# A change to a kernel

A Trainium2 kernel in Tile for eight cores. Each change is traced through the code before it is run; then its result is given, and at the end why.

## The inputs

From the reference program:

~~~python
kernel_name = 'mk_seq_preln_d1_jaxref_r8_de9815'
~~~

The reference program's inputs, by name, type and shape, before any split over the cores:

~~~text
L0_attn_x: bfloat16 [16, 512, 128]
L0_attn_wq: bfloat16 [128, 128]
L0_attn_wk: bfloat16 [128, 128]
L0_attn_wv: bfloat16 [128, 128]
L0_attn_wo: bfloat16 [128, 128]
L0_attn_gn_w: bfloat16 [128]
L0_attn_gn_b: bfloat16 [128]
L0_ffn_router_w: bfloat16 [128, 8]
L0_ffn_w1: bfloat16 [8, 128, 128]
L0_ffn_w2: bfloat16 [8, 128, 128]
L0_ffn_shared_gate_up: bfloat16 [128, 256]
L0_ffn_shared_down: bfloat16 [128, 128]
L0_ffn_shared_gate_w: bfloat16 [128, 1]
~~~

## The kernel

This version passes the check below.

~~~python
import numpy as np
import ml_dtypes
import concourse.bass as bass
from concourse import mybir
from concourse.libnrt import (
    PhysicalAddress,
    get_dma_mask_from_physical,
    logical_to_physical_core_id,
)
BF = mybir.dt.bfloat16
F32 = mybir.dt.float32
ALU = mybir.AluOpType
AF = mybir.ActivationFunctionType
EPS = 1e-5
def input_shard_spec():
    return {"L0_attn_x": (("core_a", "core_b", "hbm"), None, None)}
def _tables():
    lo, hi = np.log(1.0 - 0.999), np.log(1.0 - 0.9)
    gam = 1.0 - np.exp(np.linspace(lo, hi, 16))
    p = np.arange(128)
    ident = np.eye(128)
    mask = (np.arange(32)[None, :] >= (p % 32)[:, None]).astype(np.float64)
    scan = np.zeros((128, 32, 16))
    same = (((p % 32) // 8)[:, None] == (np.arange(32) // 8)[None, :]).astype(np.float64)
    scan[:, :, 1:] = same[:, :, None]
    tok = np.arange(16)[None, :] * 32 + (p % 32)[:, None]
    dv = np.zeros((128, 16, 4, 8))
    for r in range(4):
        g = gam[(p // 32) * 4 + r]
        dv[:, :, r, :] = (g[:, None] ** (256.0 - tok))[:, :, None]
    dy = gam[p // 8][:, None] ** (np.arange(512)[None, :] - 256.0)
    c16 = np.concatenate(
        [ident, mask, scan.reshape(128, 512), dv.reshape(128, 512), dy], axis=1
    ).astype(ml_dtypes.bfloat16)
    ones = (p[:, None] // 8 == p[None, :] // 8) / 8.0
    rmask = ((p // 8) % 4)[:, None] == np.arange(4)[None, :]
    c32 = np.concatenate([ones, rmask], axis=1).astype(np.float32)
    return c16, c32
def kernel(tc, ins, outs):
    nc = tc.nc
    out = outs[0]
    x = ins["L0_attn_x"]
    c16, c32 = _tables()
    k16 = nc.inline_tensor(c16, name="k16")
    k32 = nc.inline_tensor(c32, name="k32")
    with (
        tc.sbuf_pool(name="cst", bufs=1) as cp,
        tc.sbuf_pool(name="sb", bufs=1) as sp,
        tc.sbuf_pool(name="rot", bufs=3) as rp,
        tc.psum_pool(name="ps", bufs=1) as pp,
    ):
        def big(name):
            return pp.tile([128, 1024], F32, name=name, tag="big", bufs=2)
        def one(name, dt=F32):
            return pp.tile([128, 512], dt, name=name, tag="one", bufs=4)
        xs = [cp.tile([128, 512], BF, name=f"xs{s}") for s in range(2)]
        for s in range(2):
            nc.sync.dma_start(out=xs[s][:], in_=x[s].rearrange("(p c) d -> p (c d)", c=4))
        K = cp.tile([128, c16.shape[1]], BF, name="K")
        nc.scalar.dma_start(out=K[:, 0:128], in_=k16[:, 0:128])
        wraw = cp.tile([128, 4, 128], BF, name="wraw")
        for i, n in enumerate(("wq", "wk", "wv", "wo")):
            nc.gpsimd.dma_start(out=wraw[:, i, :], in_=ins["L0_attn_" + n][:, :])
        nc.sync.dma_start(out=K[:, 128:], in_=k16[:, 128:])
        K2 = cp.tile([128, 132], F32, name="K2")
        nc.scalar.dma_start(out=K2[:], in_=k32[:, :])
        ident = K[:, 0:128]
        cmask = K[:, 128:160]
        smask = K[:, 160:672]
        dv = K[:, 672:1184]
        dy = K[:, 1184:1696]
        bones = K2[:, 0:128]
        gnw = cp.tile([128, 2], BF, name="gnw")
        nc.scalar.dma_start(out=gnw[:, 0:1], in_=ins["L0_attn_gn_w"][:].unsqueeze(1))
        nc.scalar.dma_start(out=gnw[:, 1:2], in_=ins["L0_attn_gn_b"][:].unsqueeze(1))
        rw = cp.tile([128, 9], BF, name="rw")
        nc.scalar.dma_start(out=rw[:, 0:8], in_=ins["L0_ffn_router_w"][:, :])
        nc.scalar.dma_start(out=rw[:, 8:9], in_=ins["L0_ffn_shared_gate_w"][:, :])
        w1 = cp.tile([128, 10, 128], BF, name="w1")
        nc.sync.dma_start(out=w1[:, 0:8, :], in_=ins["L0_ffn_w1"][:].rearrange("e d f -> d e f"))
        nc.sync.dma_start(
            out=w1[:, 8:10, :],
            in_=ins["L0_ffn_shared_gate_up"][:].rearrange("d (t f) -> d t f", t=2),
        )
        w2 = cp.tile([128, 9, 128], BF, name="w2")
        nc.sync.dma_start(out=w2[:, 0:8, :], in_=ins["L0_ffn_w2"][:].rearrange("e f d -> f e d"))
        nc.sync.dma_start(out=w2[:, 8, :], in_=ins["L0_ffn_shared_down"][:, :])
        gnf = cp.tile([128, 2], F32, name="gnf")
        nc.vector.tensor_copy(gnf[:], gnw[:])
        wps = one("wps", BF)
        for i in range(4):
            nc.tensor.transpose(wps[:, 128 * i : 128 * i + 128], wraw[:, i, :], ident)
        wT = cp.tile([128, 512], BF, name="wT")
        nc.vector.tensor_copy(wT[:], wps[:])
        wkv = wT[:, 128:384].rearrange("p (t g c) -> p g t c", t=2, g=4)
        vpad = [cp.tile([128, 16, 4, 32], BF, name=f"vpad{s}") for s in range(2)]
        for s in range(2):
            nc.gpsimd.memset(vpad[s][:], 0.0)
        nhalf = cp.tile([128, 4], F32, name="nhalf")
        nc.gpsimd.memset(nhalf[:], -0.5)
        def rsqrt(dst, src):
            nc.gpsimd.tensor_scalar(out=dst, in0=src, scalar1=EPS, scalar2=None, op0=ALU.add)
            nc.gpsimd.tensor_tensor(out=dst, in0=dst, in1=nhalf[:, 0 : dst.shape[1]], op=ALU.pow)
        def layernorm(src, dst, nm):
            st = sp.tile([128, 4, 6], F32, name=f"st{nm}")
            mv = sp.tile([128, 4, 2], F32, name=f"mv{nm}")
            for k in range(4):
                nc.vector.bn_stats(st[:, k, :], src[:, 128 * k : 128 * k + 128])
                nc.vector.bn_aggr(mv[:, k, :], st[:, k, :])
            rs = sp.tile([128, 4], F32, name=f"rs{nm}")
            rsqrt(rs[:], mv[:, :, 1])
            for k in range(4):
                nc.vector.tensor_scalar(
                    out=dst[:, 128 * k : 128 * k + 128],
                    in0=src[:, 128 * k : 128 * k + 128],
                    scalar1=mv[:, k, 0:1],
                    scalar2=rs[:, k : k + 1],
                    op0=ALU.subtract,
                    op1=ALU.mult,
                )
        st8 = [dict() for _ in range(2)]
        def a_ln(s):
            d = st8[s]
            xn = sp.tile([128, 512], BF, name=f"xn{s}")
            layernorm(xs[s], xn, f"a{s}")
            tp = one(f"tp{s}", BF)
            for k in range(4):
                nc.tensor.transpose(tp[:, 128 * k : 128 * k + 128], xn[:, 128 * k : 128 * k + 128], ident)
            xnT = sp.tile([128, 512], BF, name=f"xnT{s}")
            nc.scalar.activation(
                out=xnT[:].rearrange("c (p k) -> c k p", k=4),
                in_=tp[:].rearrange("c (k p) -> c k p", k=4),
                func=AF.Copy,
            )
            d["xnT"] = xnT
        def a_proj(s):
            d = st8[s]
            xnT = d["xnT"]
            q = one(f"q{s}")
            nc.tensor.matmul(q[:], lhsT=wT[:, 0:128], rhs=xnT[:], start=True, stop=True)
            k = one(f"k{s}")
            nc.tensor.matmul(k[:], lhsT=wT[:, 128:256], rhs=xnT[:], start=True, stop=True)
            qT = sp.tile([128, 512], BF, name=f"qT{s}")
            nc.scalar.activation(out=qT[:], in_=q[:], func=AF.Copy)
            kT = sp.tile([128, 512], BF, name=f"kT{s}")
            nc.scalar.activation(out=kT[:], in_=k[:], func=AF.Copy)
            qb = sp.tile([128, 4, 512], BF, name=f"qb{s}")
            for r in range(4):
                eng = nc.vector if r < 2 else nc.gpsimd
                eng.tensor_scalar(
                    out=qb[:, r, :], in0=qT[:], scalar1=K2[:, 128 + r : 129 + r], scalar2=None, op0=ALU.mult
                )
            kv = big(f"kv{s}")
            for c in range(16):
                for g in range(4):
                    nc.tensor.matmul(
                        kv[32 * g : 32 * g + 32, 64 * c : 64 * c + 64],
                        lhsT=xnT[:, 32 * c : 32 * c + 32],
                        rhs=wkv[:, g],
                        start=True,
                        stop=True,
                    )
            kt = sp.tile([128, 16, 32], BF, name=f"kt{s}")
            kvv = kv[:].rearrange("p (c t e) -> p c t e", t=2, e=32)
            nc.scalar.activation(out=kt[:], in_=kvv[:, :, 0, :], func=AF.Copy)
            vd = vpad_diag(vpad[s])
            nc.vector.tensor_tensor(
                out=vd,
                in0=kvv[:, :, 1, :].rearrange("p c (r e) -> p c r e", r=4),
                in1=dv.rearrange("p (c r e) -> p c r e", c=16, r=4),
                op=ALU.mult,
            )
            d.update(qT=qT, kT=kT, qb=qb, kt=kt)
        def vpad_diag(v):
            a = v[:].rearrange("p c r e -> p c (r e)")
            n = a.copy()
            return bass.AP(n.tensor, n.offset, [list(n.ap[0]), [128, 16], [40, 4], [1, 8]])
        def a_state(s):
            d = st8[s]
            kt = d["kt"]
            A = one(f"A{s}")
            for c in range(16):
                slot = (c + 1) % 16
                for g in range(4):
                    P = slice(32 * g, 32 * g + 32)
                    nc.tensor.matmul(
                        A[P].rearrange("p (v b) -> p v b", b=16)[:, :, slot],
                        lhsT=kt[P, c, :],
                        rhs=vpad_diag(vpad[s])[P, c],
                        start=True,
                        stop=True,
                    )
            U = sp.tile([128, 512], BF, name=f"U{s}")
            nc.vector.tensor_tensor_scan(
                out=U[:], data0=A[:], data1=smask, initial=0.0, op0=ALU.add, op1=ALU.mult
            )
            d["U"] = U
        def a_score(s):
            d = st8[s]
            kT, qb = d["kT"], d["qb"]
            pm = sp.tile([128, 16, 4, 32], BF, name=f"pm{s}")
            for h in range(2):
                S = big(f"S{s}{h}")
                for c in range(8):
                    cc = 8 * h + c
                    for g in range(4):
                        P = slice(32 * g, 32 * g + 32)
                        nc.tensor.matmul(
                            S[P, 128 * c : 128 * c + 128],
                            lhsT=kT[P, 32 * cc : 32 * cc + 32],
                            rhs=qb[P, :, 32 * cc : 32 * cc + 32],
                            start=True,
                            stop=True,
                        )
                nc.vector.tensor_tensor(
                    out=pm[:, 8 * h : 8 * h + 8].rearrange("p c r i -> p (c r) i"),
                    in0=S[:].rearrange("p (a i) -> p a i", i=32),
                    in1=cmask.unsqueeze(1).to_broadcast([128, 32, 32]),
                    op=ALU.mult,
                )
            d["pm"] = pm
        def a_y(s):
            d = st8[s]
            pm, U, qT = d["pm"], d["U"], d["qT"]
            y = one(f"y{s}")
            Uv = U[:].rearrange("p (v b) -> p v b", b=16)
            for c in range(16):
                T = slice(32 * c, 32 * c + 32)
                if c:
                    for g in range(4):
                        P = slice(32 * g, 32 * g + 32)
                        nc.tensor.matmul(y[P, T], lhsT=Uv[P, :, c], rhs=qT[P, T], start=True, stop=False)
                for r in range(4):
                    for g in range(4):
                        P = slice(32 * g, 32 * g + 32)
                        nc.tensor.matmul(
                            y[P, T],
                            lhsT=vpad[s][P, c, r, :],
                            rhs=pm[P, c, r, :],
                            start=(c == 0 and r == 0),
                            stop=(r == 3),
                        )
            yd = sp.tile([128, 512], BF, name=f"yd{s}")
            sq = sp.tile([128, 512], BF, name=f"ysq{s}")
            stt = sp.tile([128, 6], F32, name=f"yst{s}")
            nc.vector.tensor_tensor(out=yd[:], in0=y[:], in1=dy, op=ALU.mult)
            nc.vector.bn_stats(stt[:], yd[:])
            mv = sp.tile([128, 3], F32, name=f"ymv{s}")
            nc.vector.bn_aggr(mv[:, 0:2], stt[:])
            nc.vector.tensor_tensor(out=mv[:, 2:3], in0=mv[:, 0:1], in1=mv[:, 0:1], op=ALU.mult)
            gp = one(f"gp{s}")
            nc.tensor.matmul(gp[:, 0:3], lhsT=bones, rhs=mv[:], start=True, stop=True)
            gs = sp.tile([128, 3], F32, name=f"gs{s}")
            nc.vector.tensor_copy(gs[:], gp[:, 0:3])
            g2 = sp.tile([128, 4], F32, name=f"g2{s}")
            nc.vector.tensor_tensor(out=g2[:, 0:1], in0=gs[:, 1:2], in1=gs[:, 2:3], op=ALU.add)
            nc.vector.tensor_tensor(out=g2[:, 1:2], in0=gs[:, 0:1], in1=gs[:, 0:1], op=ALU.mult)
            nc.vector.tensor_tensor(out=g2[:, 0:1], in0=g2[:, 0:1], in1=g2[:, 1:2], op=ALU.subtract)
            rsqrt(g2[:, 2:3], g2[:, 0:1])
            ab = sp.tile([128, 2], F32, name=f"ab{s}")
            nc.vector.tensor_tensor(out=ab[:, 0:1], in0=g2[:, 2:3], in1=gnf[:, 0:1], op=ALU.mult)
            nc.vector.tensor_tensor(out=g2[:, 3:4], in0=gs[:, 0:1], in1=ab[:, 0:1], op=ALU.mult)
            nc.vector.tensor_tensor(out=ab[:, 1:2], in0=gnf[:, 1:2], in1=g2[:, 3:4], op=ALU.subtract)
            yn = sp.tile([128, 512], BF, name=f"yn{s}")
            nc.vector.tensor_scalar(
                out=yn[:], in0=yd[:], scalar1=ab[:, 0:1], scalar2=ab[:, 1:2], op0=ALU.mult, op1=ALU.add
            )
            x2p = one(f"x2p{s}")
            nc.tensor.matmul(x2p[:], lhsT=ident, rhs=xs[s][:], start=True, stop=False)
            ynv = yn[:].rearrange("c (p k) -> c k p", k=4)
            for k in range(4):
                nc.tensor.matmul(
                    x2p[:, 128 * k : 128 * k + 128], lhsT=ynv[:, k, :], rhs=wT[:, 384:512], start=False, stop=(k == 3)
                )
            x2 = sp.tile([128, 512], BF, name=f"x2{s}")
            nc.scalar.activation(out=x2[:], in_=x2p[:], func=AF.Copy)
            d["x2"] = x2
        def f_ln(s):
            d = st8[s]
            x2 = d["x2"]
            xn = sp.tile([128, 512], BF, name=f"xf{s}")
            layernorm(x2, xn, f"f{s}")
            tp = one(f"tf{s}", BF)
            for k in range(4):
                nc.tensor.transpose(tp[:, 128 * k : 128 * k + 128], xn[:, 128 * k : 128 * k + 128], ident)
            xT = sp.tile([128, 512], BF, name=f"xfT{s}")
            nc.scalar.activation(out=xT[:], in_=tp[:], func=AF.Copy)
            d["xfT"] = xT
        def f_route(s):
            d = st8[s]
            xT = d["xfT"]
            lp = one(f"lp{s}")
            for k in range(4):
                nc.tensor.matmul(
                    lp[:, 9 * k : 9 * k + 9], lhsT=xT[:, 128 * k : 128 * k + 128], rhs=rw[:], start=True, stop=True
                )
            z = sp.tile([128, 4, 9], F32, name=f"z{s}")
            nc.vector.tensor_copy(z[:].rearrange("p a b -> p (a b)"), lp[:, 0:36])
            m8 = sp.tile([128, 4, 8], F32, name=f"m8{s}")
            for k in range(4):
                nc.vector.max(m8[:, k, :], z[:, k, 0:8])
            sel = sp.tile([128, 4, 8], F32, name=f"sel{s}")
            nc.vector.tensor_tensor(
                out=sel[:], in0=z[:, :, 0:8], in1=m8[:, :, 1:2].to_broadcast([128, 4, 8]), op=ALU.is_ge
            )
            nc.vector.tensor_tensor(
                out=z[:, :, 0:8], in0=z[:, :, 0:8], in1=m8[:, :, 0:1].to_broadcast([128, 4, 8]), op=ALU.subtract
            )
            t = sp.tile([128, 4, 9], F32, name=f"t{s}")
            nc.scalar.activation(out=t[:], in_=z[:], func=AF.Tanh, scale=0.5)
            den = sp.tile([128, 4, 8], F32, name=f"den{s}")
            nc.vector.tensor_scalar(
                out=den[:], in0=t[:, :, 0:8], scalar1=-0.5, scalar2=0.5, op0=ALU.mult, op1=ALU.add
            )
            nc.vector.reciprocal(den[:], den[:])
            nc.vector.tensor_scalar(out=den[:], in0=den[:], scalar1=-1.0, scalar2=None, op0=ALU.add)
            sm = sp.tile([128, 4], F32, name=f"sm{s}")
            nc.vector.tensor_reduce(out=sm[:], in_=den[:], axis=mybir.AxisListType.X, op=ALU.add)
            nc.vector.reciprocal(sm[:], sm[:])
            nc.vector.tensor_tensor(out=den[:], in0=den[:], in1=sel[:], op=ALU.mult)
            cw = sp.tile([128, 4, 9], BF, name=f"cw{s}")
            nc.vector.tensor_tensor(
                out=cw[:, :, 0:8], in0=den[:], in1=sm[:].unsqueeze(2).to_broadcast([128, 4, 8]), op=ALU.mult
            )
            nc.vector.tensor_scalar(
                out=cw[:, :, 8:9], in0=t[:, :, 8:9], scalar1=0.5, scalar2=0.5, op0=ALU.mult, op1=ALU.add
            )
            d["cw"] = cw
        def f_moe(s):
            d = st8[s]
            xT, cw, x2 = d["xfT"], d["cw"], d["x2"]
            op = one(f"op{s}")
            nc.tensor.matmul(op[:], lhsT=ident, rhs=x2[:], start=True, stop=False)
            for u in range(5):
                hp = big(f"hp{s}{u}")
                for i in range(2):
                    nc.tensor.matmul(
                        hp[:, 512 * i : 512 * i + 512], lhsT=w1[:, 2 * u + i, :], rhs=xT[:], start=True, stop=True
                    )
                h = rp.tile([128, 1024], BF, name=f"h{s}{u}", tag="h")
                if u < 4:
                    nc.scalar.activation(out=h[:], in_=hp[:], func=AF.Silu)
                else:
                    nc.scalar.activation(out=h[:, 0:512], in_=hp[:, 0:512], func=AF.Silu)
                    nc.vector.tensor_tensor(out=h[:, 0:512], in0=hp[:, 512:1024], in1=h[:, 0:512], op=ALU.mult)
                for i in range(2 if u < 4 else 1):
                    e = 2 * u + i
                    cb = one(f"cb{s}{e}")
                    for k in range(4):
                        nc.tensor.matmul(
                            cb[:, 128 * k : 128 * k + 128],
                            lhsT=cw[:, k, e : e + 1].to_broadcast([128, 128]),
                            rhs=ident,
                            start=True,
                            stop=True,
                        )
                    hc = rp.tile([128, 512], BF, name=f"hc{s}{e}", tag="hc")
                    nc.vector.tensor_tensor(
                        out=hc[:], in0=cb[:], in1=h[:, 512 * i : 512 * i + 512], op=ALU.mult
                    )
                    for k in range(4):
                        nc.tensor.matmul(
                            op[:, 128 * k : 128 * k + 128],
                            lhsT=hc[:, 128 * k : 128 * k + 128],
                            rhs=w2[:, e, :],
                            start=False,
                            stop=(e == 8 and k == 3),
                        )
            o = cp.tile([128, 512], BF, name=f"o{s}")
            nc.scalar.activation(out=o[:], in_=op[:], func=AF.Copy)
            d["o"] = o
        for f in (a_ln, a_proj, a_state, a_score, a_y, f_ln, f_route, f_moe):
            for s in range(2):
                f(s)
        recv = cp.tile([128, 8, 2, 512], BF, name="recv")
        ov = out[:].rearrange("(r s) (p c) d -> p r s (c d)", s=2, c=4)
        with tc.collective(replica_groups=[list(range(8))], shared_outs=[recv[:]], sems=2) as cc:
            total = [0, 0]
            for arm in tc.SwitchCoreId([mybir.EngineType.Pool, mybir.EngineType.SP]):
                r = arm.logical % 8
                if r:
                    dst = logical_to_physical_core_id(arm.logical - r, arm.node_id_4)
                    pa = PhysicalAddress.from_phys(dst, node_id=arm.node_id_4)
                    mask = get_dma_mask_from_physical(arm.pa.phys, dst)
                    for s in range(2):
                        cc.remote_dma(
                            recv[:, r, s, :],
                            st8[s]["o"][:],
                            remote_sem=cc.sems[s],
                            pid=pa.pnc,
                            routing_id=pa.rid,
                            dma_engine_mask=mask,
                        )
                else:
                    cc.wait_entry_barrier(synchronizes=[recv[:]])
                    inc = 0
                    for k in range(1, 8):
                        src = logical_to_physical_core_id(arm.logical + k, arm.node_id_4)
                        inc += bin(get_dma_mask_from_physical(src, arm.pa.phys)).count("1")
                    for s in range(2):
                        nc.sync.dma_start(out=ov[:, 0, s], in_=st8[s]["o"][:])
                        cc.wait_inc(cc.sems[s], inc, acquire=[recv[:, :, s, :]])
                        nc.sync.dma_start(out=ov[:, 1:8, s], in_=recv[:, 1:8, s, :])
~~~

## The check

Each version is built for the chip and then run in the instruction-level simulator with its race detector on. The run must end, and the outputs must be finite and agree with the reference within bounds. A version can fail by a data race, a semaphore race, a deadlock, NaN or inf, wrong values, a read of memory that it has not written, or a refusal by the build. The simulator fills memory that was never written with NaN and refuses most reads of bytes that still belong to an earlier tile. Tile gives a tile its slot at its first write; tiles of one tag take their slots in the order in which the code first writes them, while other ready work may be reordered; a deadlock over slots is found when the kernel is built.

## Change 1, to the kernel above

~~~diff
--- before.py
+++ after.py
@@ -19,22 +19,19 @@
     gam = 1.0 - np.exp(np.linspace(lo, hi, 16))
     p = np.arange(128)
     ident = np.eye(128)
-    mask = (np.arange(32)[None, :] >= (p % 32)[:, None]).astype(np.float64)
-    scan = np.zeros((128, 32, 16))
-    same = (((p % 32) // 8)[:, None] == (np.arange(32) // 8)[None, :]).astype(np.float64)
-    scan[:, :, 1:] = same[:, :, None]
-    tok = np.arange(16)[None, :] * 32 + (p % 32)[:, None]
-    dv = np.zeros((128, 16, 4, 8))
-    for r in range(4):
-        g = gam[(p // 32) * 4 + r]
-        dv[:, :, r, :] = (g[:, None] ** (256.0 - tok))[:, :, None]
+    cent = ident - 1.0 / 128.0
+    cmask = (np.arange(64)[None, :] >= (p % 64)[:, None]).astype(np.float64)
+    hmask = (p[:, None] // 8 == p[None, :] // 8).astype(np.float64)
+    tok = np.arange(4)[None, :] * 128 + p[:, None]
+    dv = gam[None, None, p // 8] ** (256.0 - tok[:, :, None])
     dy = gam[p // 8][:, None] ** (np.arange(512)[None, :] - 256.0)
+    ones = np.full((128, 1), 1.0 / 128.0)
     c16 = np.concatenate(
-        [ident, mask, scan.reshape(128, 512), dv.reshape(128, 512), dy], axis=1
+        [ident, cent, ones, cmask, hmask, dv.reshape(128, 512), dy], axis=1
     ).astype(ml_dtypes.bfloat16)
-    ones = (p[:, None] // 8 == p[None, :] // 8) / 8.0
+    bones = hmask / 8.0
     rmask = ((p // 8) % 4)[:, None] == np.arange(4)[None, :]
-    c32 = np.concatenate([ones, rmask], axis=1).astype(np.float32)
+    c32 = np.concatenate([rmask, bones], axis=1).astype(np.float32)
     return c16, c32
 def kernel(tc, ins, outs):
     nc = tc.nc
@@ -53,93 +50,113 @@
             return pp.tile([128, 1024], F32, name=name, tag="big", bufs=2)
         def one(name, dt=F32):
             return pp.tile([128, 512], dt, name=name, tag="one", bufs=4)
-        xs = [cp.tile([128, 512], BF, name=f"xs{s}") for s in range(2)]
-        for s in range(2):
-            nc.sync.dma_start(out=xs[s][:], in_=x[s].rearrange("(p c) d -> p (c d)", c=4))
+        xs = [cp.tile([128, 4, 128], BF, name=f"xs{s}") for s in range(2)]
+        xr = [cp.tile([128, 512], BF, name=f"xr{s}") for s in range(2)]
         K = cp.tile([128, c16.shape[1]], BF, name="K")
-        nc.scalar.dma_start(out=K[:, 0:128], in_=k16[:, 0:128])
         wraw = cp.tile([128, 4, 128], BF, name="wraw")
-        for i, n in enumerate(("wq", "wk", "wv", "wo")):
-            nc.gpsimd.dma_start(out=wraw[:, i, :], in_=ins["L0_attn_" + n][:, :])
-        nc.sync.dma_start(out=K[:, 128:], in_=k16[:, 128:])
         K2 = cp.tile([128, 132], F32, name="K2")
-        nc.scalar.dma_start(out=K2[:], in_=k32[:, :])
-        ident = K[:, 0:128]
-        cmask = K[:, 128:160]
-        smask = K[:, 160:672]
-        dv = K[:, 672:1184]
-        dy = K[:, 1184:1696]
-        bones = K2[:, 0:128]
         gnw = cp.tile([128, 2], BF, name="gnw")
-        nc.scalar.dma_start(out=gnw[:, 0:1], in_=ins["L0_attn_gn_w"][:].unsqueeze(1))
-        nc.scalar.dma_start(out=gnw[:, 1:2], in_=ins["L0_attn_gn_b"][:].unsqueeze(1))
         rw = cp.tile([128, 9], BF, name="rw")
-        nc.scalar.dma_start(out=rw[:, 0:8], in_=ins["L0_ffn_router_w"][:, :])
-        nc.scalar.dma_start(out=rw[:, 8:9], in_=ins["L0_ffn_shared_gate_w"][:, :])
         w1 = cp.tile([128, 10, 128], BF, name="w1")
+        w2 = cp.tile([128, 9, 128], BF, name="w2")
+        nc.sync.dma_start(out=xs[0][:], in_=x[0].rearrange("(k p) d -> p k d", p=128))
+        nc.scalar.dma_start(out=K[:, 0:257], in_=k16[:, 0:257])
+        nc.sync.dma_start(out=wraw[:, 0, :], in_=ins["L0_attn_wq"][:, :])
+        nc.scalar.dma_start(out=wraw[:, 1, :], in_=ins["L0_attn_wk"][:, :])
+        nc.sync.dma_start(out=wraw[:, 2, :], in_=ins["L0_attn_wv"][:, :])
+        nc.scalar.dma_start(out=xs[1][:], in_=x[1].rearrange("(k p) d -> p k d", p=128))
+        nc.sync.dma_start(out=K2[:], in_=k32[:, :])
+        nc.sync.dma_start(out=K[:, 257:], in_=k16[:, 257:])
+        nc.sync.dma_start(out=wraw[:, 3, :], in_=ins["L0_attn_wo"][:, :])
+        nc.sync.dma_start(out=gnw[:, 0:1], in_=ins["L0_attn_gn_w"][:].unsqueeze(1))
+        nc.sync.dma_start(out=gnw[:, 1:2], in_=ins["L0_attn_gn_b"][:].unsqueeze(1))
+        nc.sync.dma_start(out=rw[:, 0:8], in_=ins["L0_ffn_router_w"][:, :])
+        nc.sync.dma_start(out=rw[:, 8:9], in_=ins["L0_ffn_shared_gate_w"][:, :])
         nc.sync.dma_start(out=w1[:, 0:8, :], in_=ins["L0_ffn_w1"][:].rearrange("e d f -> d e f"))
         nc.sync.dma_start(
             out=w1[:, 8:10, :],
             in_=ins["L0_ffn_shared_gate_up"][:].rearrange("d (t f) -> d t f", t=2),
         )
-        w2 = cp.tile([128, 9, 128], BF, name="w2")
+        for s in range(2):
+            nc.sync.dma_start(out=xr[s][:], in_=x[s].rearrange("(p c) d -> p (c d)", c=4))
         nc.sync.dma_start(out=w2[:, 0:8, :], in_=ins["L0_ffn_w2"][:].rearrange("e f d -> f e d"))
         nc.sync.dma_start(out=w2[:, 8, :], in_=ins["L0_ffn_shared_down"][:, :])
-        gnf = cp.tile([128, 2], F32, name="gnf")
-        nc.vector.tensor_copy(gnf[:], gnw[:])
-        wps = one("wps", BF)
-        for i in range(4):
-            nc.tensor.transpose(wps[:, 128 * i : 128 * i + 128], wraw[:, i, :], ident)
-        wT = cp.tile([128, 512], BF, name="wT")
-        nc.vector.tensor_copy(wT[:], wps[:])
-        wkv = wT[:, 128:384].rearrange("p (t g c) -> p g t c", t=2, g=4)
-        vpad = [cp.tile([128, 16, 4, 32], BF, name=f"vpad{s}") for s in range(2)]
-        for s in range(2):
-            nc.gpsimd.memset(vpad[s][:], 0.0)
+        ident = K[:, 0:128]
+        cent = K[:, 128:256]
+        ones = K[:, 256:257]
+        cmask = K[:, 257:321]
+        hmask = K[:, 321:449]
+        dv = K[:, 449:961]
+        dy = K[:, 961:1473]
+        rmask = K2[:, 0:4]
+        bones = K2[:, 4:132]
         nhalf = cp.tile([128, 4], F32, name="nhalf")
         nc.gpsimd.memset(nhalf[:], -0.5)
-        def rsqrt(dst, src):
-            nc.gpsimd.tensor_scalar(out=dst, in0=src, scalar1=EPS, scalar2=None, op0=ALU.add)
-            nc.gpsimd.tensor_tensor(out=dst, in0=dst, in1=nhalf[:, 0 : dst.shape[1]], op=ALU.pow)
-        def layernorm(src, dst, nm):
-            st = sp.tile([128, 4, 6], F32, name=f"st{nm}")
-            mv = sp.tile([128, 4, 2], F32, name=f"mv{nm}")
-            for k in range(4):
-                nc.vector.bn_stats(st[:, k, :], src[:, 128 * k : 128 * k + 128])
+        vpad = [cp.tile([128, 4, 512], BF, name=f"vpad{s}") for s in range(2)]
+        for s in range(2):
+            nc.gpsimd.memset(vpad[s][:].bitcast(F32), 0.0)
+        def vdiag(s, k):
+            v = vpad[s][:, k, :]
+            return bass.AP(v.tensor, v.offset, [list(v.ap[0]), [32, 4], [136, 4], [1, 8]])
+        st8 = [dict() for _ in range(2)]
+        def a_stat(s):
+            d = st8[s]
+            st = sp.tile([128, 4, 6], F32, name=f"st{s}")
+            mv = sp.tile([128, 4, 2], F32, name=f"mv{s}")
+            for k in range(4):
+                nc.vector.bn_stats(st[:, k, :], xs[s][:, k, :])
+            for k in range(4):
                 nc.vector.bn_aggr(mv[:, k, :], st[:, k, :])
-            rs = sp.tile([128, 4], F32, name=f"rs{nm}")
-            rsqrt(rs[:], mv[:, :, 1])
-            for k in range(4):
-                nc.vector.tensor_scalar(
-                    out=dst[:, 128 * k : 128 * k + 128],
-                    in0=src[:, 128 * k : 128 * k + 128],
-                    scalar1=mv[:, k, 0:1],
-                    scalar2=rs[:, k : k + 1],
-                    op0=ALU.subtract,
-                    op1=ALU.mult,
-                )
-        st8 = [dict() for _ in range(2)]
-        def a_ln(s):
-            d = st8[s]
-            xn = sp.tile([128, 512], BF, name=f"xn{s}")
-            layernorm(xs[s], xn, f"a{s}")
-            tp = one(f"tp{s}", BF)
-            for k in range(4):
-                nc.tensor.transpose(tp[:, 128 * k : 128 * k + 128], xn[:, 128 * k : 128 * k + 128], ident)
-            xnT = sp.tile([128, 512], BF, name=f"xnT{s}")
-            nc.scalar.activation(
-                out=xnT[:].rearrange("c (p k) -> c k p", k=4),
-                in_=tp[:].rearrange("c (k p) -> c k p", k=4),
-                func=AF.Copy,
-            )
-            d["xnT"] = xnT
+            rs = sp.tile([128, 4], F32, name=f"rs{s}")
+            rs2 = sp.tile([128, 4], F32, name=f"rs2{s}")
+            rsb = sp.tile([128, 4], BF, name=f"rsb{s}")
+            nc.vector.tensor_scalar(out=rs[:], in0=mv[:, :, 1], scalar1=EPS, scalar2=None, op0=ALU.add)
+            nc.vector.reciprocal(rs2[:], rs[:])
+            nc.gpsimd.tensor_tensor(out=rsb[:], in0=rs[:], in1=nhalf[:], op=ALU.pow)
+            d.update(rs2=rs2, rsb=rsb)
+        def a_xT(s):
+            d = st8[s]
+            tp = one(f"tp{s}")
+            for k in range(4):
+                nc.tensor.matmul(
+                    tp[:, 128 * k : 128 * k + 128], lhsT=xs[s][:, k, :], rhs=ident, start=True, stop=True
+                )
+            xT = sp.tile([128, 512], BF, name=f"xT{s}")
+            nc.scalar.activation(out=xT[:], in_=tp[:], func=AF.Copy)
+            d["xT"] = xT
+        def weights():
+            ws = cp.tile([128, 3], F32, name="ws")
+            nc.vector.tensor_reduce(out=ws[:], in_=wraw[:, 0:3, :], axis=mybir.AxisListType.X, op=ALU.add)
+            wm = cp.tile([128, 3], F32, name="wm")
+            nc.vector.tensor_scalar(out=wm[:], in0=ws[:], scalar1=1.0 / 128.0, scalar2=None, op0=ALU.mult)
+            wc = cp.tile([128, 3, 128], BF, name="wc")
+            nc.vector.tensor_tensor(
+                out=wc[:],
+                in0=wraw[:, 0:3, :],
+                in1=wm[:].unsqueeze(2).to_broadcast([128, 3, 128]),
+                op=ALU.subtract,
+            )
+            wps = one("wps")
+            for i in range(3):
+                nc.tensor.matmul(wps[:, 128 * i : 128 * i + 128], lhsT=wc[:, i, :], rhs=ident, start=True, stop=True)
+            wT = cp.tile([128, 384], BF, name="wT")
+            nc.scalar.activation(out=wT[:], in_=wps[:, 0:384], func=AF.Copy)
+            return wT
+        def weights_o():
+            wps = one("wpo")
+            nc.tensor.matmul(wps[:, 0:256], lhsT=wraw[:, 3, :], rhs=K[:, 0:256], start=True, stop=True)
+            wo = cp.tile([128, 256], BF, name="wo")
+            nc.scalar.activation(out=wo[:], in_=wps[:, 0:256], func=AF.Copy)
+            gnf = cp.tile([128, 2], F32, name="gnf")
+            nc.vector.tensor_copy(gnf[:], gnw[:])
+            return wo, gnf
         def a_proj(s):
             d = st8[s]
-            xnT = d["xnT"]
+            xT = d["xT"]
+            k = one(f"k{s}")
+            nc.tensor.matmul(k[:], lhsT=wT[:, 128:256], rhs=xT[:], start=True, stop=True)
             q = one(f"q{s}")
-            nc.tensor.matmul(q[:], lhsT=wT[:, 0:128], rhs=xnT[:], start=True, stop=True)
-            k = one(f"k{s}")
-            nc.tensor.matmul(k[:], lhsT=wT[:, 128:256], rhs=xnT[:], start=True, stop=True)
+            nc.tensor.matmul(q[:], lhsT=wT[:, 0:128], rhs=xT[:], start=True, stop=True)
             qT = sp.tile([128, 512], BF, name=f"qT{s}")
             nc.scalar.activation(out=qT[:], in_=q[:], func=AF.Copy)
             kT = sp.tile([128, 512], BF, name=f"kT{s}")
@@ -148,102 +165,149 @@
             for r in range(4):
                 eng = nc.vector if r < 2 else nc.gpsimd
                 eng.tensor_scalar(
-                    out=qb[:, r, :], in0=qT[:], scalar1=K2[:, 128 + r : 129 + r], scalar2=None, op0=ALU.mult
+                    out=qb[:, r, :], in0=qT[:], scalar1=rmask[:, r : r + 1], scalar2=None, op0=ALU.mult
                 )
             kv = big(f"kv{s}")
-            for c in range(16):
-                for g in range(4):
+            for c in range(4):
+                nc.tensor.matmul(
+                    kv[:, 256 * c : 256 * c + 256],
+                    lhsT=xT[:, 128 * c : 128 * c + 128],
+                    rhs=wT[:, 128:384],
+                    start=True,
+                    stop=True,
+                )
+            kt = sp.tile([128, 4, 128], BF, name=f"kt{s}")
+            kvv = kv[:].rearrange("p (c t e) -> p c t e", c=4, t=2)
+            nc.scalar.activation(out=kt[:], in_=kvv[:, :, 0, :], func=AF.Copy)
+            for c in range(4):
+                nc.vector.scalar_tensor_tensor(
+                    out=vdiag(s, c),
+                    in0=kvv[:, c, 1, :].rearrange("p (g r e) -> p g r e", g=4, r=4),
+                    scalar=d["rs2"][:, c : c + 1],
+                    in1=dv[:, 128 * c : 128 * c + 128].rearrange("p (g r e) -> p g r e", g=4, r=4),
+                    op0=ALU.mult,
+                    op1=ALU.mult,
+                )
+            d.update(qT=qT, kT=kT, qb=qb, kt=kt)
+        def a_state(s):
+            d = st8[s]
+            kt = d["kt"]
+            A = big(f"A{s}")
+            for b in range(1, 8):
+                m, odd = b // 2, b % 2
+                n = m + odd
+                for c in range(n):
+                    P = slice(0, 64) if (odd and c == m) else slice(0, 128)
                     nc.tensor.matmul(
-                        kv[32 * g : 32 * g + 32, 64 * c : 64 * c + 64],
-                        lhsT=xnT[:, 32 * c : 32 * c + 32],
-                        rhs=wkv[:, g],
-                        start=True,
-                        stop=True,
+                        A[:, 128 * b - 128 : 128 * b],
+                        lhsT=kt[P, c, :],
+                        rhs=vdiag(s, c)[P],
+                        start=(c == 0),
+                        stop=(c == n - 1),
                     )
-            kt = sp.tile([128, 16, 32], BF, name=f"kt{s}")
-            kvv = kv[:].rearrange("p (c t e) -> p c t e", t=2, e=32)
-            nc.scalar.activation(out=kt[:], in_=kvv[:, :, 0, :], func=AF.Copy)
-            vd = vpad_diag(vpad[s])
+            U = sp.tile([128, 7, 128], BF, name=f"U{s}")
             nc.vector.tensor_tensor(
-                out=vd,
-                in0=kvv[:, :, 1, :].rearrange("p c (r e) -> p c r e", r=4),
-                in1=dv.rearrange("p (c r e) -> p c r e", c=16, r=4),
+                out=U[:],
+                in0=A[:, 0:896].rearrange("p (b v) -> p b v", b=7),
+                in1=hmask.unsqueeze(1).to_broadcast([128, 7, 128]),
                 op=ALU.mult,
             )
-            d.update(qT=qT, kT=kT, qb=qb, kt=kt)
-        def vpad_diag(v):
-            a = v[:].rearrange("p c r e -> p c (r e)")
-            n = a.copy()
-            return bass.AP(n.tensor, n.offset, [list(n.ap[0]), [128, 16], [40, 4], [1, 8]])
-        def a_state(s):
-            d = st8[s]
-            kt = d["kt"]
-            A = one(f"A{s}")
-            for c in range(16):
-                slot = (c + 1) % 16
-                for g in range(4):
-                    P = slice(32 * g, 32 * g + 32)
-                    nc.tensor.matmul(
-                        A[P].rearrange("p (v b) -> p v b", b=16)[:, :, slot],
-                        lhsT=kt[P, c, :],
-                        rhs=vpad_diag(vpad[s])[P, c],
-                        start=True,
-                        stop=True,
-                    )
-            U = sp.tile([128, 512], BF, name=f"U{s}")
-            nc.vector.tensor_tensor_scan(
-                out=U[:], data0=A[:], data1=smask, initial=0.0, op0=ALU.add, op1=ALU.mult
-            )
             d["U"] = U
+        def a_rbc(s):
+            d = st8[s]
+            R = sp.tile([128, 512], BF, name=f"R{s}")
+            rb = one(f"rb{s}")
+            for k in range(4):
+                nc.tensor.matmul(
+                    rb[:, 128 * k : 128 * k + 128],
+                    lhsT=d["rsb"][:, k : k + 1].to_broadcast([128, 128]),
+                    rhs=ident,
+                    start=True,
+                    stop=True,
+                )
+            nc.vector.tensor_tensor(out=R[:], in0=rb[:], in1=dy, op=ALU.mult)
+            d["R"] = R
         def a_score(s):
             d = st8[s]
             kT, qb = d["kT"], d["qb"]
-            pm = sp.tile([128, 16, 4, 32], BF, name=f"pm{s}")
+            pm = sp.tile([128, 4, 4, 256], BF, name=f"pm{s}")
             for h in range(2):
-                S = big(f"S{s}{h}")
-                for c in range(8):
-                    cc = 8 * h + c
-                    for g in range(4):
-                        P = slice(32 * g, 32 * g + 32)
-                        nc.tensor.matmul(
-                            S[P, 128 * c : 128 * c + 128],
-                            lhsT=kT[P, 32 * cc : 32 * cc + 32],
-                            rhs=qb[P, :, 32 * cc : 32 * cc + 32],
-                            start=True,
-                            stop=True,
-                        )
-                nc.vector.tensor_tensor(
-                    out=pm[:, 8 * h : 8 * h + 8].rearrange("p c r i -> p (c r) i"),
-                    in0=S[:].rearrange("p (a i) -> p a i", i=32),
-                    in1=cmask.unsqueeze(1).to_broadcast([128, 32, 32]),
-                    op=ALU.mult,
-                )
+                for gp in range(2):
+                    S = big(f"S{s}{h}{gp}")
+                    for c in range(2):
+                        cc = 2 * h + c
+                        for a in range(2):
+                            for gg in range(2):
+                                g = 2 * gp + gg
+                                P = slice(32 * g, 32 * g + 32)
+                                T = slice(128 * cc + 64 * a, 128 * cc + 64 * a + 64)
+                                nc.tensor.matmul(
+                                    S[64 * a : 64 * a + 64, 512 * gg + 256 * c : 512 * gg + 256 * c + 256],
+                                    lhsT=kT[P, T],
+                                    rhs=qb[P, :, T],
+                                    start=True,
+                                    stop=True,
+                                )
+                    dst = pm[:, 2 * gp : 2 * gp + 2, 2 * h : 2 * h + 2, :]
+                    if gp == 0:
+                        nc.vector.tensor_tensor(
+                            out=dst.rearrange("p g c (r i) -> p g (c r) i", i=64),
+                            in0=S[:].rearrange("p (g a i) -> p g a i", g=2, i=64),
+                            in1=cmask.unsqueeze(1).unsqueeze(1).to_broadcast([128, 2, 8, 64]),
+                            op=ALU.mult,
+                        )
+                    else:
+                        pr = rp.tile([128, 2, 512], BF, name=f"pr{s}{h}", tag="pr")
+                        nc.scalar.activation(
+                            out=pr[:], in_=S[:].rearrange("p (g a) -> p g a", g=2), func=AF.Copy
+                        )
+                        for gg in range(2):
+                            eng = nc.gpsimd if gg else nc.vector
+                            eng.tensor_tensor(
+                                out=dst[:, gg].rearrange("p c (r i) -> p (c r) i", i=64),
+                                in0=pr[:, gg, :].rearrange("p (a i) -> p a i", i=64),
+                                in1=cmask.unsqueeze(1).to_broadcast([128, 8, 64]),
+                                op=ALU.mult,
+                            )
             d["pm"] = pm
         def a_y(s):
             d = st8[s]
             pm, U, qT = d["pm"], d["U"], d["qT"]
-            y = one(f"y{s}")
-            Uv = U[:].rearrange("p (v b) -> p v b", b=16)
-            for c in range(16):
-                T = slice(32 * c, 32 * c + 32)
-                if c:
-                    for g in range(4):
-                        P = slice(32 * g, 32 * g + 32)
-                        nc.tensor.matmul(y[P, T], lhsT=Uv[P, :, c], rhs=qT[P, T], start=True, stop=False)
+            y = [one(f"y{s}{a}") for a in range(2)]
+            for c in range(4):
+                for a in range(2):
+                    b = 2 * c + a
+                    if b:
+                        T = slice(64 * b, 64 * b + 64)
+                        nc.tensor.matmul(
+                            y[a][:, 64 * c : 64 * c + 64], lhsT=U[:, b - 1, :], rhs=qT[:, T], start=True, stop=False
+                        )
                 for r in range(4):
                     for g in range(4):
-                        P = slice(32 * g, 32 * g + 32)
-                        nc.tensor.matmul(
-                            y[P, T],
-                            lhsT=vpad[s][P, c, r, :],
-                            rhs=pm[P, c, r, :],
-                            start=(c == 0 and r == 0),
-                            stop=(r == 3),
-                        )
+                        for a in range(2):
+                            P = slice(64 * a, 64 * a + 64)
+                            nc.tensor.matmul(
+                                y[a][32 * g : 32 * g + 32, 64 * c : 64 * c + 64],
+                                lhsT=vpad[s][P, c, 128 * r + 32 * g : 128 * r + 32 * g + 32],
+                                rhs=pm[P, g, c, 64 * r : 64 * r + 64],
+                                start=(c == 0 and a == 0 and r == 0),
+                                stop=(r == 3),
+                            )
+            d["y"] = y
+        def a_gn(s):
+            d = st8[s]
+            y, R = d["y"], d["R"]
             yd = sp.tile([128, 512], BF, name=f"yd{s}")
-            sq = sp.tile([128, 512], BF, name=f"ysq{s}")
+            ydv = yd[:].rearrange("p (c a i) -> p c a i", a=2, i=64)
+            Rv = R[:].rearrange("p (c a i) -> p c a i", a=2, i=64)
+            for a in range(2):
+                nc.vector.tensor_tensor(
+                    out=ydv[:, :, a, :],
+                    in0=y[a][:, 0:256].rearrange("p (c i) -> p c i", i=64),
+                    in1=Rv[:, :, a, :],
+                    op=ALU.mult,
+                )
             stt = sp.tile([128, 6], F32, name=f"yst{s}")
-            nc.vector.tensor_tensor(out=yd[:], in0=y[:], in1=dy, op=ALU.mult)
             nc.vector.bn_stats(stt[:], yd[:])
             mv = sp.tile([128, 3], F32, name=f"ymv{s}")
             nc.vector.bn_aggr(mv[:, 0:2], stt[:])
@@ -255,8 +319,10 @@
             g2 = sp.tile([128, 4], F32, name=f"g2{s}")
             nc.vector.tensor_tensor(out=g2[:, 0:1], in0=gs[:, 1:2], in1=gs[:, 2:3], op=ALU.add)
             nc.vector.tensor_tensor(out=g2[:, 1:2], in0=gs[:, 0:1], in1=gs[:, 0:1], op=ALU.mult)
-            nc.vector.tensor_tensor(out=g2[:, 0:1], in0=g2[:, 0:1], in1=g2[:, 1:2], op=ALU.subtract)
-            rsqrt(g2[:, 2:3], g2[:, 0:1])
+            nc.vector.scalar_tensor_tensor(
+                out=g2[:, 0:1], in0=g2[:, 0:1], scalar=EPS, in1=g2[:, 1:2], op0=ALU.add, op1=ALU.subtract
+            )
+            nc.gpsimd.tensor_tensor(out=g2[:, 2:3], in0=g2[:, 0:1], in1=nhalf[:, 0:1], op=ALU.pow)
             ab = sp.tile([128, 2], F32, name=f"ab{s}")
             nc.vector.tensor_tensor(out=ab[:, 0:1], in0=g2[:, 2:3], in1=gnf[:, 0:1], op=ALU.mult)
             nc.vector.tensor_tensor(out=g2[:, 3:4], in0=gs[:, 0:1], in1=ab[:, 0:1], op=ALU.mult)
@@ -265,26 +331,38 @@
             nc.vector.tensor_scalar(
                 out=yn[:], in0=yd[:], scalar1=ab[:, 0:1], scalar2=ab[:, 1:2], op0=ALU.mult, op1=ALU.add
             )
-            x2p = one(f"x2p{s}")
-            nc.tensor.matmul(x2p[:], lhsT=ident, rhs=xs[s][:], start=True, stop=False)
-            ynv = yn[:].rearrange("c (p k) -> c k p", k=4)
-            for k in range(4):
-                nc.tensor.matmul(
-                    x2p[:, 128 * k : 128 * k + 128], lhsT=ynv[:, k, :], rhs=wT[:, 384:512], start=False, stop=(k == 3)
-                )
+            d["yn"] = yn[:].rearrange("c (p k) -> c k p", k=4)
+        def f_ln(s):
+            d = st8[s]
+            xc = one(f"xc{s}")
+            nc.tensor.matmul(
+                xc[:], lhsT=cent, rhs=d["xT"][:].rearrange("c (p k) -> c k p", k=4), start=True, stop=False
+            )
+            nc.tensor.matmul(xc[:], lhsT=wo[:, 128:256], rhs=d["yn"], start=False, stop=True)
+            sq = sp.tile([128, 512], BF, name=f"sq{s}")
+            nc.scalar.activation(out=sq[:], in_=xc[:], func=AF.Square)
             x2 = sp.tile([128, 512], BF, name=f"x2{s}")
-            nc.scalar.activation(out=x2[:], in_=x2p[:], func=AF.Copy)
-            d["x2"] = x2
-        def f_ln(s):
-            d = st8[s]
-            x2 = d["x2"]
-            xn = sp.tile([128, 512], BF, name=f"xf{s}")
-            layernorm(x2, xn, f"f{s}")
-            tp = one(f"tf{s}", BF)
-            for k in range(4):
-                nc.tensor.transpose(tp[:, 128 * k : 128 * k + 128], xn[:, 128 * k : 128 * k + 128], ident)
+            nc.scalar.activation(out=x2[:], in_=xc[:], func=AF.Copy)
+            vp = one(f"vp{s}")
+            for k in range(4):
+                nc.tensor.matmul(
+                    vp[:, k : k + 1], lhsT=sq[:, 128 * k : 128 * k + 128], rhs=ones, start=True, stop=True
+                )
+            ve = sp.tile([128, 4], F32, name=f"ve{s}")
+            nc.vector.tensor_scalar(out=ve[:], in0=vp[:, 0:4], scalar1=EPS, scalar2=None, op0=ALU.add)
+            vb = sp.tile([128, 4], BF, name=f"vb{s}")
+            nc.gpsimd.tensor_tensor(out=vb[:], in0=ve[:], in1=nhalf[:], op=ALU.pow)
+            bc = one(f"bc{s}")
+            for k in range(4):
+                nc.tensor.matmul(
+                    bc[:, 128 * k : 128 * k + 128],
+                    lhsT=vb[:, k : k + 1].to_broadcast([128, 128]),
+                    rhs=ident,
+                    start=True,
+                    stop=True,
+                )
             xT = sp.tile([128, 512], BF, name=f"xfT{s}")
-            nc.scalar.activation(out=xT[:], in_=tp[:], func=AF.Copy)
+            nc.vector.tensor_tensor(out=xT[:], in0=bc[:], in1=x2[:], op=ALU.mult)
             d["xfT"] = xT
         def f_route(s):
             d = st8[s]
@@ -328,9 +406,13 @@
             d["cw"] = cw
         def f_moe(s):
             d = st8[s]
-            xT, cw, x2 = d["xfT"], d["cw"], d["x2"]
+            xT, cw = d["xfT"], d["cw"]
             op = one(f"op{s}")
-            nc.tensor.matmul(op[:], lhsT=ident, rhs=x2[:], start=True, stop=False)
+            nc.tensor.matmul(op[:], lhsT=ident, rhs=xr[s][:], start=True, stop=False)
+            for k in range(4):
+                nc.tensor.matmul(
+                    op[:, 128 * k : 128 * k + 128], lhsT=d["yn"][:, k, :], rhs=wo[:, 0:128], start=False, stop=False
+                )
             for u in range(5):
                 hp = big(f"hp{s}{u}")
                 for i in range(2):
@@ -369,7 +451,18 @@
             o = cp.tile([128, 512], BF, name=f"o{s}")
             nc.scalar.activation(out=o[:], in_=op[:], func=AF.Copy)
             d["o"] = o
-        for f in (a_ln, a_proj, a_state, a_score, a_y, f_ln, f_route, f_moe):
+        a_xT(0)
+        wT = weights()
+        a_stat(0)
+        a_xT(1)
+        a_proj(0)
+        a_stat(1)
+        a_proj(1)
+        for f in (a_state, a_score, a_rbc, a_y):
+            for s in range(2):
+                f(s)
+        wo, gnf = weights_o()
+        for f in (a_gn, f_ln, f_route, f_moe):
             for s in range(2):
                 f(s)
         recv = cp.tile([128, 8, 2, 512], BF, name="recv")
~~~

### Trace

1. Hunks in order.
- `_tables`: c16 becomes `[ident, cent, ones, cmask, hmask, dv, dy]`; c32 becomes `[rmask, bones]`.
- Loads: `xs` becomes [128,4,128] with token 128k+p; new `xr` with token 4p+c; DMAs are reordered; memset goes through `bitcast(F32)`; `vpad` becomes [128,4,512] with `vdiag`.
- `a_ln`/`rsqrt`/`layernorm` go; `a_stat`, `a_xT`, `weights`, `weights_o` arrive (tag "one").
- `a_proj`, `a_state`: 128-token kv chunks; A moves to tag "big".
- `a_rbc`, `a_score`, `a_y`, `a_gn`: R, 64-token blocks, two y banks, tag "pr".
- `f_ln`, `f_moe`: centred LN in transposed form; residual from `xr` plus yn·wo.
- Driver order at the end; the exchange is untouched.

2. Constants. Widths are 128+128+1+64+128+512+512 = 1473. The slices end at 128, 256, 257, 321, 449, 961, 1473, and the DMAs split at 257. K2 is 4+128 = 132. `cent` entries are 127/128 and -1/128, both exact in bf16. Slices at odd columns start at even byte addresses; the Trainium skill's SBUF page asks only for element alignment. dv has shape (128,4,128) with token 128c+p, head column//8. This closes.

3. PSUM space. "big" is 2 bufs of 4 KiB, which is 4 banks; "one" is 4 banks. The total stays at 8. SBUF additions are a few KiB per slice (pm 8 KiB each, pr 3×2 KiB), far below the limit.

4. Weights. The old code transposed wraw, so wraw[m,d] holds d along the free axis. `tensor_reduce` over X gives the mean over d after 1/128, which is what centring x requires. `lhsT=wc, rhs=ident` gives wT[d,m]. The columns q, k, v are 0, 128, 256; `rhs=wT[:,128:384]` is k then v, matching `kvv` with t=2. For wo, `lhsT=wraw[:,3,:]`, `rhs=K[:,0:256]` gives wo transposed in 0:128 and, centred over outputs, in 128:256. Both users pick the right half.

5. Is the missing rs factor restored? k_j and v_j each lack rs_j; `rs2` = 1/(var+eps) enters vdiag, which feeds both state and intra-block products. q_i lacks rs_i; R = rsb·dy supplies it. rb[m,128k+n] = rsb[n,k] through the identity, in token order 128k+p, as in dy. Closed.

6. `vdiag`: offsets 32g+136r+e = 128r+32g+8r+e; the maximum is 96+408+7 = 511, inside 512. The read `128*r+32*g : +32` then holds head r's eight columns and zeros, the zeros from the memset on all 512 bf16. In `a_state` the free order (g,r,e) is 32g+8r+e, the head order. The scalar_tensor_tensor has one PSUM tensor, one SBUF tensor and an SBUF pointer scalar, all from partition 0, with three free dims. Only one tensor input comes from PSUM.

7. `a_state`. b=1: n=1, P=0:64, cols 0:128. b=2: n=1, full chunk 0. b=3: chunk 0 full, chunk 1 half. b=7: chunks 0,1,2 full and chunk 3 half, cols 768:896. That is tokens below 64b. Every region is 128 columns within one bank, and each group finishes before the next start flag; cleared bits leave its data. The K=64 writes share row groups with the K=128 ones, so no disjoint row tiles meet here. U reads exactly 0:896, all written.

8. `a_score`. S bank gg receives only row tile g = 2gp+gg: could two row tiles collide in one bank? With gp=1, g=2 goes to bank 0 and g=3 to bank 1, in another tile. Column tiles 64a are separate partitions. Columns 512gg+256c+64r+i match the view (g, c·r, i). cmask tests i ≥ p%64, with p=64a+j the key. pm's c stride 256 equals 4·64, so (c r) merges. GpSimd reads only `pr` and K in SBUF, never S.

9. `a_y` accumulation bits. c=0, a=0: no U term; start at r=0 for each quadrant. c=0, a=1: U[:,0] starts y[1] over all quadrants, then r=0 adds because `a == 0` is false. c=1: U[:,1] starts cols 64:128 of y[0]; its bank clear touches only finished columns 0:64. c=3: U[:,5], U[:,6]. Rows 0:64 write y[0] and rows 64:128 write y[1], so the two row tiles use different banks. The full-height U matmul overlaps the row groups of both. Columns 0:256 are complete before `a_gn` reads them.

10. Slots of "one". y00, y01, y10, y11 fill four slots, and `wpo` comes next. Does anything needed to free y00 wait on wpo? The `yd` products need y, R (computed in `a_rbc`) and nothing from `weights_o`. The gnf copy needs gnw only. So y00 frees, wpo enters, its ScalarE copy frees it, and gp0 follows. y01's first write precedes y00's, without a cycle. Earlier: rb0/rb1 wait on k1/q1, which ScalarE copies release. "big": A0 waits for kv0, whose readers need `a_stat(0)`, already independent of A0. "pr" frees after its two readers. `f_ln` holds xc, vp, bc one after another; vp's chain depends on sq, not bc. No cycle is found.

11. GN and LN. `bones` is fp32 of 1/8 blocks as before. `scalar_tensor_tensor` computes (E+eps)-mean², then pow -0.5 in SBUF on GpSimd. In `f_ln`, xT viewed "c (p k) -> c k p" yields column 128k+p for token 4p+k, the same as yn's view. The 3-D rhs against a 512-column output needs equal element counts: 4·128 = 512. vp columns 0:4 are each one complete start/stop group. vb broadcast gives bc[m,128k+n]=vb[n,k], matching x2's order. Routing and experts read xfT in the old order.

12. `f_moe`: `xr` puts token 4p+c at partition p, block c. yn[:,k,:] gives partition p, token 4p+k. The first op matmul starts the whole bank, and the rest accumulate. xr is loaded before use under that name. `wo`, `gnf`, `wT` are assigned before the calls that read them; the removed `rsqrt` and `wkv` have no remaining printed caller.

13. Precision. rsb, R, vb and centred x2 are bf16, each a rounding of about 0.2–0.4%. vb scales a token's logits together, so it cannot reorder experts. dv spans about 1e-12 to 1e12, within bf16 range; dy undoes it after fp32 sums. No infinity arises.

14. Weighing. No certain fault is found. The riskiest access is the y pair with two 64-row tiles and selective start flags, closed by `y = [one(f"y{s}{a}") for a in range(2)]` and `start=(c == 0 and a == 0 and r == 0)`. What remains is a builder limit on the new three-dim patterns or a tolerance. The forecast is a pass.

Verdict before the run: it passes the check (chance of passing: 84 in 100).

### Result

The version was refused by the build.

~~~text
AssertionError: scalar_tensor_tensor: out lowers to [[2048, 128], [32, 4], [136, 4], [1, 8]], which has 3 free dimensions of more than one element; the compiler back end takes at most two besides the partition dimension (contiguous dimensions merge: slice or rearrange the operand so that they do, or issue one scalar_tensor_tensor per outer index) (the compiler back end: "ScalarTensorTensor instruction requires 2D or 3D inputs")
~~~

## Trying a fix

The message is about the output of the `scalar_tensor_tensor` in `a_proj`. `out=vdiag(s, c)` covers 128 partitions at row pitch 4·512 = 2048, then g at step 32, r at step 136 and e at step 1. Neither 4·136 nor 8·1 equals the next outer step, so nothing merges and three free dimensions remain where this instruction takes two. The change set this off by replacing a `tensor_tensor` with the form that also multiplies by `rs2`. A repair has to give each `scalar_tensor_tensor` at most two free dimensions and keep that factor in fp32. Fixing g leaves [136, 4] and [1, 8]. Scaling `dv` beforehand would need another tile, so the loop over g is preferred. The other `scalar_tensor_tensor`, in `a_gn`, works on single columns.

~~~diff
--- before.py
+++ after.py
@@ -181,12 +181,14 @@
             nc.scalar.activation(out=kt[:], in_=kvv[:, :, 0, :], func=AF.Copy)
             for c in range(4):
-                nc.vector.scalar_tensor_tensor(
-                    out=vdiag(s, c),
-                    in0=kvv[:, c, 1, :].rearrange("p (g r e) -> p g r e", g=4, r=4),
-                    scalar=d["rs2"][:, c : c + 1],
-                    in1=dv[:, 128 * c : 128 * c + 128].rearrange("p (g r e) -> p g r e", g=4, r=4),
-                    op0=ALU.mult,
-                    op1=ALU.mult,
-                )
+                for g in range(4):
+                    F = 128 * c + 32 * g
+                    nc.vector.scalar_tensor_tensor(
+                        out=vdiag(s, c)[:, g],
+                        in0=kvv[:, c, 1, 32 * g : 32 * g + 32].rearrange("p (r e) -> p r e", r=4),
+                        scalar=d["rs2"][:, c : c + 1],
+                        in1=dv[:, F : F + 32].rearrange("p (r e) -> p r e", r=4),
+                        op0=ALU.mult,
+                        op1=ALU.mult,
+                    )
             d.update(qT=qT, kT=kT, qb=qb, kt=kt)
         def a_state(s):
~~~

Each output now has free dimensions [136, 4] and [1, 8], and both inputs are 32 contiguous elements, so the refusal should go. The four values of g write the same elements as before, with the same scalar and the same products. There are 32 instructions over both sequences in place of 8, and no new memory. The main risk is a second fault hidden so far: the matmul in `a_state` still reads `vdiag` with three free dimensions. A pass is likelier. Chance of passing: 77 in 100.

The patched version passed the check.

The run confirms that the build accepts the two-dimensional writes, and that the values agree; the patched version was not run on a chip. The hidden risk did not show: `a_state` still reads `vdiag` with three free dimensions. The patch cures the fault for the check at the cost of four instructions per chunk in place of one. That a repair "has to" keep the factor "in fp32" is unproven: `vpad` is bf16 anyway.

## Why change 1 failed

The rule comes from the message: of an operand of `scalar_tensor_tensor`, at most two free dimensions of more than one element may remain after contiguous ones merge. Before the change the same kind of diagonal write, through `vpad_diag`, was a `tensor_tensor`, and that version passed with three free dimensions, so the limit did not reach it.

On a chip. The build refuses this version, so no program exists and nothing reaches a chip.

The trace in hindsight. Step 6 went wrong. It described the `scalar_tensor_tensor` as having "three free dims" and raised no objection. It counted the very dimensions that the build refuses and did not ask whether this instruction accepts what `tensor_tensor` accepted in the old `vpad_diag` write.

The diff showed the warning: a diagonal write moved from one instruction to another while its pattern kept three dimensions. Step 14 did leave open "a builder limit on the new three-dim patterns", but named no instruction and ranked the y banks as riskier. The patched version passed with the y banks as they were.

Step 10 also names the wrong tiles in "rb0/rb1 wait on k1/q1". With four slots of "one", the tiles in front of them are k0, q0, k1 and q1, so rb0 and rb1 need only two of these four to be freed, and k0 and q0 come first. The finding that there is no cycle does not change.

To carry over. When a write with a hand-built pattern moves from `tensor_tensor` to `scalar_tensor_tensor`, count the free dimensions that remain after merging, on every operand; the build takes at most two.
